# Rescheduling of the start-up phase: adapter-A take, expert-group flips and slots, and the first residual loads split over two DMA queues

A Trainium2 kernel in raw Bass, reviewed for correctness before it was run.

## The reference

~~~python
import numpy as np
import jax
import jax.numpy as jnp
def _softmax(x, axis=-1):
    return jax.nn.softmax(x, axis=axis)
def _gelu(x):
    return jax.nn.gelu(x, approximate=True)
def _silu(x):
    return jax.nn.silu(x)
def _sigmoid(x):
    return jax.nn.sigmoid(x)
def _layernorm(x, axis=-1, eps=1e-05):
    m = jnp.mean(x, axis=axis, keepdims=True)
    v = jnp.var(x, axis=axis, keepdims=True)
    return (x - m) / jnp.sqrt(v + eps)
def _scatter_add(tgt, idx, src, axis=0):
    return tgt.at[idx].add(src)
def _segment_sum(src, seg, n):
    return jax.ops.segment_sum(src, seg, n)
kernel_name = 'mk_adaln_ffn_d1_seqx_r2_bef02c'
def setup_inputs(seed: int=0):
    np.random.seed(seed)
    _w = jnp.asarray
    def _rec_inputs():
        import jax
        import jax.numpy as jnp
        _rk = jax.random.key(seed)
        x = -0.000125 + 0.9999 * jax.random.normal(jax.random.fold_in(_rk, 1), (8, 512, 2048), jnp.float32)
        _lenS = 512 - jax.random.randint(jax.random.fold_in(_rk, 7), (8,), 0, max(1, 512 // 4) + 1, jnp.int32)
        _lenS2 = 512 - jax.random.randint(jax.random.fold_in(_rk, 8), (8,), 0, max(1, 512 // 4) + 1, jnp.int32)
        itok_B_3_7 = jax.random.randint(jax.random.fold_in(_rk, 11), (8,), 3, 8, jnp.int32)
        return (x, itok_B_3_7)
    x, itok_B_3_7 = _rec_inputs()
    def _L0_cond_setup():
        import jax, jax.numpy as jnp
        import numpy as np
        RANK = 16
        ALPHA = 16.0
        SCALING = ALPHA / RANK
        N_ADAPTERS = 8
        IN_F = 2048
        OUT_F = 2048
        BATCH = 4
        SEQ = 1024
        key = jax.random.key(seed)
        kx, ka, kb, ki = jax.random.split(key, 4)
        x = jax.random.normal(kx, (BATCH, SEQ, IN_F), dtype=jnp.float32)
        A = jax.random.normal(ka, (N_ADAPTERS, OUT_F, RANK), dtype=jnp.float32) * 0.02
        B = jax.random.normal(kb, (N_ADAPTERS, RANK, IN_F), dtype=jnp.float32) * 0.02
        adapter_ids = jax.random.randint(ki, (BATCH,), 0, N_ADAPTERS, dtype=jnp.int32)
        return {'x': x, 'A': A, 'B': B, 'adapter_ids': adapter_ids}
    _L0_cond_all = _L0_cond_setup()
    _L0_cond_in = {k: v for k, v in _L0_cond_all.items() if k in ('A', 'B')}
    del _L0_cond_all
    def _L0_ffn_setup():
        import jax, jax.numpy as jnp
        import numpy as np
        TOP_K = 2
        SCALING = 32.0 / 64.0
        key = jax.random.key(seed)
        ks = jax.random.split(key, 6)
        Bsz, S, Din, Dout, R, E = (4, 1024, 2048, 2048, 64, 16)
        x = jax.random.normal(ks[0], (Bsz, S, Din), dtype=jnp.float32)
        base_w = jax.random.normal(ks[1], (Dout, Din), dtype=jnp.float32) * 0.02
        base_b = jax.random.normal(ks[2], (Dout,), dtype=jnp.float32) * 0.02
        A = jax.random.normal(ks[3], (R, Din), dtype=jnp.float32) * (1.0 / np.sqrt(Din))
        B = jax.random.normal(ks[4], (E, Dout, R), dtype=jnp.float32) * 0.02
        router_w = jax.random.normal(ks[5], (E, Din), dtype=jnp.float32) * 0.02
        return {'x': x, 'base_w': base_w, 'base_b': base_b, 'A': A, 'B': B, 'router_w': router_w}
    _L0_ffn_all = _L0_ffn_setup()
    _L0_ffn_in = {k: v for k, v in _L0_ffn_all.items() if k in ('base_w', 'base_b', 'A', 'B', 'router_w')}
    del _L0_ffn_all
    return {'x': x, 'itok_B_3_7': itok_B_3_7, 'L0_cond_A': _L0_cond_in['A'], 'L0_cond_B': _L0_cond_in['B'], 'L0_ffn_base_w': _L0_ffn_in['base_w'], 'L0_ffn_base_b': _L0_ffn_in['base_b'], 'L0_ffn_A': _L0_ffn_in['A'], 'L0_ffn_B': _L0_ffn_in['B'], 'L0_ffn_router_w': _L0_ffn_in['router_w']}
def reference(x, itok_B_3_7, L0_cond_A, L0_cond_B, L0_ffn_base_w, L0_ffn_base_b, L0_ffn_A, L0_ffn_B, L0_ffn_router_w):
    import jax
    import jax.numpy as jnp
    def _L0_cond_ref(x, A, B, adapter_ids):
        import jax, jax.numpy as jnp
        import numpy as np
        RANK = 16
        ALPHA = 16.0
        SCALING = ALPHA / RANK
        N_ADAPTERS = 8
        IN_F = 2048
        OUT_F = 2048
        BATCH = 4
        SEQ = 1024
        B_sel = B[adapter_ids]
        A_sel = A[adapter_ids]
        Bx = jnp.einsum('bni,bri->bnr', x, B_sel)
        out = jnp.einsum('bnr,bor->bno', Bx, A_sel)
        return out * SCALING
    def _L0_ffn_ref(x, base_w, base_b, A, B, router_w):
        import jax, jax.numpy as jnp
        import numpy as np
        TOP_K = 2
        SCALING = 32.0 / 64.0
        base_out = jnp.einsum('bsi,oi->bso', x, base_w) + base_b
        res_hidden = jnp.einsum('bsi,ri->bsr', x, A)
        logits = jnp.einsum('bsi,ei->bse', x, router_w)
        probs = jax.nn.softmax(logits, axis=-1)
        topw, topi = jax.lax.top_k(probs, TOP_K)
        topw = topw / (jnp.sum(topw, axis=-1, keepdims=True) + 1e-06)
        num_experts = B.shape[0]
        combine = jnp.sum(jax.nn.one_hot(topi, num_experts, dtype=x.dtype) * topw[..., None], axis=-2)
        delta = jnp.einsum('bse,bsr,eor->bso', combine, res_hidden, B)
        return base_out + delta * SCALING
    x = x + _L0_ffn_ref(_L0_cond_ref(x, L0_cond_A, L0_cond_B, itok_B_3_7), L0_ffn_base_w, L0_ffn_base_b, L0_ffn_A, L0_ffn_B, L0_ffn_router_w)
    return x
_drawn_inputs = setup_inputs
def setup_inputs(seed=0):
    import zlib
    import numpy as np
    out = dict(_drawn_inputs(seed))
    spreads = {}
    factors = {'L0_ffn_base_b': 2.768, 'L0_ffn_A': 8.0, 'L0_ffn_B': 8.0, 'L0_ffn_router_w': 8.0}
    for name, (base, spread) in spreads.items():
        noise = np.random.default_rng([zlib.crc32(name.encode()), seed]).standard_normal(out[name].shape)
        drawn = base * np.exp(spread * noise) if base else spread * noise
        out[name] = jnp.asarray(drawn.astype(out[name].dtype))
    for name, factor in factors.items():
        out[name] = (out[name] * factor).astype(out[name].dtype)
    return out
~~~

## The kernel before

This version passed the check below.

~~~python
from contextlib import ExitStack
import concourse.bass as bass
from concourse import mybir
F32 = mybir.dt.float32
F32R = mybir.dt.float32r
I32 = mybir.dt.int32
U32 = mybir.dt.uint32
ALU = mybir.AluOpType
ACT = mybir.ActivationFunctionType
AX = mybir.AxisListType
P = 128
BANK = 512
RING = 8
XRING = 8
def adaln_ffn(nc, x, itok, cond_A, cond_B, base_w, base_b, ffn_A, ffn_B, router_w, out):
    NB, T, D = x.shape
    NAD, _, RK = cond_A.shape
    E, O, R = ffn_B.shape
    NT = T // P
    NC = D // BANK
    KD = D // P
    KC = KD // NC
    OC = O // BANK
    EH = E // 2
    NP = E // 2
    MT = OC * NT
    assert T == BANK and NB * RK == P and NAD * RK == P and 2 * R == P and EH * RK == P and D == O
    W_GROUPS = O // (NT * P)
    PIECES = 2 * W_GROUPS
    NW = PIECES * KD
    TB_R, TB = 2 * RK, 3 * RK
    SQ = 32
    RS = (R + E + SQ - 1) // SQ
    NQ = P // SQ
    XD = D // NQ // 2
    BK = 2 * RK
    ET = BANK // P
    EG = 4
    GROUPS = E // EG * OC
    PER_C = E // EG
    WB = 4
    WN = BANK // 2
    x_v = x.rearrange("b (t p) d -> b p t d", p=P)
    out_v = out.rearrange("b (t p) d -> b p t d", p=P)
    w_q = base_w.rearrange("(g t l) (q d) -> g q l t d", t=WN // SQ, l=SQ, q=NQ)
    bexp_v = ffn_B.rearrange("(i a q) (c p t) r -> c q i p a (t r)", q=2, a=EG, c=OC, t=ET)
    condb_v = cond_B.rearrange("n k d -> (n k) d").rearrange("(t l) (q d) -> q l t d", l=SQ, q=NQ)
    ffna_v = ffn_A.rearrange("(t l) (q d) -> q l t d", l=SQ, q=NQ)
    x_0 = x[0].rearrange("(t l) (q d) -> q l t d", l=SQ, q=NQ)
    x_q = x.rearrange("b (t l) (q g d) -> b g q l t d", l=SQ, q=NQ, g=2)
    condA_q = cond_A.rearrange("n (p r) k -> p n (r k)", p=P)
    with ExitStack() as ctx:
        def sb(name, shape, dt=F32):
            return ctx.enter_context(nc.sbuf_tensor(name, shape, dt))
        def sem(name):
            return ctx.enter_context(nc.semaphore(name))
        def f32(ap):
            return ap.bitcast(F32)
        g_dram = nc.dram_tensor("g_hilo", (2, P, O), F32, kind="Internal").ap()
        xbuf = [sb(f"xbuf{q}", [P, NT, D]) for q in range(2)]
        xres = xbuf[1]
        xquad = xbuf[0][:, :, :].rearrange("p t d -> p (t d)").rearrange("p (g t d) -> p g t d", g=2, d=XD)
        bexpT = sb("bexpT", [P, OC, NP, BANK])
        with (nc.sbuf_tensor("early", [P, 2, RING, WN], F32) as early,
              nc.sbuf_tensor("early_u", [P, 2, 2, EG, ET * R], F32) as early_u):
            wT = early[:, 0, :, :]
            e_early = [early_u[:, q, l, :, :] for q, l in ((1, 0), (1, 1), (0, 1))]
            a_t = early[:, 1, :, :].rearrange("p l o -> p (l o)").rearrange("p (s m) -> p s m", s=KD)
        h_r = sb("h_r", [P, 2, 2, 2, BANK], F32R)
        u_r = sb("u_r", [P, 2, 2, 2, T], F32R)
        sbx_r = sb("sbx_r", [P, 2, T], F32R)
        gm_r = sb("gm_r", [P, O], F32R)
        xT = sb("xT", [P, XRING, T])
        bT = sb("bT", [P, KD, NB // 2, BK])
        table = sb("table", [P, NB, TB])
        cur = sb("cur", [P, 2, TB])
        tmp = sb("tmp", [P, 2, T])
        bxp = tmp[:, 0, :]
        bx = sb("bx", [P, T])
        ident = sb("ident", [P, P])
        spread = sb("spread", [P, 2, P])
        pick = sb("pick", [P, 2, RK])
        mask = sb("mask", [P, 2])
        iota_e = sb("iota_e", [P, E])
        tok = sb("tok", [1, NB], I32)
        mx = sb("mx", [P, NT])
        ex = sb("ex", [P, NT, E])
        ssum = sb("ssum", [P, NT])
        rs = sb("rs", [P, NT])
        top = sb("top", [P, NT, 8])
        sel = xT[:, 0, 0:NT * 2 * E].rearrange("p (t k e) -> p t k e", t=NT, k=2)
        comb = xT[:, 1, 0:NT * E].rearrange("p (t e) -> p t e", t=NT)
        wt2 = xT[:, 1, 128:128 + 2 * NT].rearrange("p (t k) -> p t k", t=NT)
        topf = xT[:, 1, 256:256 + 2 * NT].rearrange("p (t k) -> p t k", t=NT)
        topi = xT[:, 1, 384:384 + 8 * NT].bitcast(U32).rearrange("p (t k) -> p t k", t=NT)
        combk = xT[:, 2:4, :].rearrange("p a (t e k) -> p (a t) e k", e=E, k=RK)
        flat = bexpT[:, :, :, :].rearrange("p c a o -> p (c a o)")
        def carve(at, n):
            return flat[:, at:at + n]
        conda_q = carve(0, D).rearrange("p (n f) -> p n f", n=NAD)
        condb_q = carve(D, D).rearrange("p (t d) -> p t d", t=P // SQ)
        ffna_q = carve(2 * D, RS * BANK).rearrange("p (t d) -> p t d", t=RS)
        ffnaT = carve(3 * D, KD * RS * SQ).rearrange("p (s m) -> p s m", s=KD)
        xquad0 = carve(4 * D, 4 * D).rearrange("p (t d) -> p t d", d=BANK)
        e_in = e_early + [xT[:, XRING // 2:XRING // 2 + 2, :].rearrange("p a t -> p (a t)")
                          .rearrange("p (a m) -> p a m", a=EG)]
        w_in = [xbuf[b][:, :, :].rearrange("p t d -> p (t d)").rearrange("p (h t d) -> p h t d", h=2, d=BANK)[:, h]
                for b, h in ((1, 0), (1, 1), (0, 0), (0, 1))]
        bias_n = xT[:, XRING // 2:, :].rearrange("p a t -> p (a t)")
        bT_all = xT[:, 0:XRING // 2, :].rearrange("p a t -> p (a t)").rearrange("p (j n k) -> p j n k", n=NAD, k=RK)
        grT = tmp[0:E, :, :].rearrange("e a t -> e (a t)").rearrange("e (b g k) -> e b g k", b=NB, k=RK)
        g_out = [f32(u_r[:, 0, 0, :, :]), tmp[:, :, :]] * (W_GROUPS // 2)
        ps = ctx.enter_context(nc.psum_tensor("ps", [P, 8, BANK], F32))
        HB, ACC, MISC, BXB = 2, 4, 6, 7
        s_const, s_idn, s_masks, s_iota = sem("const"), sem("idn"), sem("masks"), sem("iota")
        s_tok, s_conda, s_condb, s_small, s_bias = sem("tok"), sem("conda"), sem("condb"), sem("small"), sem("bias")
        s_load = [[sem(f"w_loaded{k}_half{h}") for k in range(WB)] for h in range(2)]
        s_ein = [sem(f"expert_in{k}") for k in range(4)]
        s_ef, s_ec = sem("experts_flipped"), sem("experts_copied")
        s_store = [sem(f"store{c}") for c in range(OC)]
        s_xres = [sem(f"xres{c}") for c in range(NC)]
        s_x0 = [sem(f"x0_loaded_half{h}") for h in range(2)]
        s_xquad = [sem(f"xquad{g}") for g in range(2)]
        s_gst, s_gm = sem("g_stored"), [sem(f"gm{c}") for c in range(NC)]
        s_biashi, s_biaslo = sem("bias_hi"), sem("bias_lo")
        s_a = sem("a_copied")
        s_wt, s_wmm = sem("w_transposed"), sem("w_used")
        s_ghi, s_glo = sem("g_hi"), sem("g_lo")
        s_fat, s_bT, s_bsel = sem("ffna_transposed"), sem("b_transposed"), sem("b_selected")
        s_sm, s_grs, s_sel, s_table = sem("ga_gr"), sem("gr_copied"), sem("gr_spread"), sem("table_done")
        s_cur = sem("cur")
        s_xe, s_bxq = sem("x_transposed"), sem("bx_products")
        s_bxp, s_lg, s_rep, s_bx = sem("bx_partial"), sem("logits"), sem("bx_spread"), sem("bx_copied")
        s_lm, s_exp, s_comb, s_ct = sem("logits_minus_max"), sem("exp"), sem("comb"), sem("comb_transposed")
        s_combk = sem("comb_by_k")
        s_up, s_uhi, s_ulo = sem("u_product"), sem("u_hi"), sem("u_lo")
        s_sbhi, s_sblo = sem("sb_hi"), sem("sb_lo")
        s_h, s_hhi, s_hlo = sem("h_done"), sem("h_hi"), sem("h_lo")
        s_acc, s_out = sem("tile_done"), sem("tile_added")
        s_dve, s_gate = sem("dve_chain"), sem("dve_gate")
        DVE_PER_FRONT = 17
        def need(eng, s, v):
            if v > 0:
                eng.wait_ge(s, v)
        class Batch:
            def __init__(self, n):
                self.n, self.half, self.q = n, n // 2, n % 2
        def batches(step):
            for n in range(NB):
                step(Batch(n), Batch(n + 1) if n + 1 < NB else None)
        def is_last(f):
            return f.n + 1 >= NB
        X_AT = {82 + 3 * j // 2: j for j in range(KD)}
        BX_AFTER = {90: 4, 101: 8}
        SLOT_AT = {103: 8, 106: 9, 109: 10, 112: 11, 115: 12, 119: 13, 123: 14}
        SLOT_LAG = 4
        GA_AFTER, SEL_AFTER = 42, 48
        AT_AT, BT_AT, FA_AT, GA_AT, SEL_AT = 6, 24, 40, 46, 54
        H_AFTER = 122
        E_AT = {30: 0, 50: 1, 62: 2, 74: 3, 82: 4, 88: 5, 92: 6, 97: 7, 102: 8, 107: 9, 112: 10, 118: 11}
        E_LATE = {1: 12, 2: 13, 5: 14, 6: 15}
        E_SLOT = (0, 1, 2, 0, 1, 2, 0, 1, 2, 0, 1, 3, 0, 3, 1, 0)
        E_FRESH, EIN_AT = 11, 103
        PIECE_AT, X0_AT = {26: 5, 51: 6, 63: 7}, 31
        GLO_AT = 40
        XRES_AT, XQ_AT = 96, 110
        EB = 0
        def e_where(g):
            return g // PER_C, g // 2 % 2, g % 2
        def e_users(g):
            return [k for k in range(g) if E_SLOT[k] == E_SLOT[g]]
        def e_next(g):
            return [k for k in range(g + 1, GROUPS) if E_SLOT[k] == E_SLOT[g]][:1]
        def load_experts(eng, g, h):
            c, q, i = e_where(g)
            if e_users(g):
                eng.wait_ge(s_ef, e_users(g)[-1] + 1)
            elif g == E_FRESH:
                eng.wait_ge(s_bxq, KD)
            half = slice(h * (P // 2), (h + 1) * (P // 2))
            eng.dma_start(e_in[E_SLOT[g]][half], bexp_v[c, q, i, half]).then_inc(s_ein[E_SLOT[g]], 16)
        def load_small(eng, qs):
            for q in qs:
                eng.dma_start(ffna_q[q * SQ:(q + 1) * SQ, 0:R // SQ, :], ffna_v[q]).then_inc(s_small, 16)
                eng.dma_start(ffna_q[q * SQ:q * SQ + E, R // SQ, :], router_w[:, q * BANK:(q + 1) * BANK])\
                   .then_inc(s_small, 16)
        def load_cond_b(eng, qs):
            for q in qs:
                eng.dma_start(condb_q[q * SQ:(q + 1) * SQ], condb_v[q]).then_inc(s_condb, 16)
        T_AT = {m: (2 * m, 2 * m + 1) for m in range(8)}
        BX_BEFORE = {4: range(0, 8), 8: range(8, 16)}
        REFILL_AT = {4: 0, 8: 1}
        H_LO_AT = 1
        BXP_AT = 8
        SPREAD_AT, MAX_AT, EXP_AT, TOP_AT, COMB_AT, COMBK_AT = 9, 9, 9, 10, 11, 12
        CT_AT = UP_AT = {13: 0, 14: 1}
        def load_xquad(eng, b, g, qs):
            for q in qs:
                eng.dma_start(xquad[q * SQ:(q + 1) * SQ, g], x_q[b, g, q]).then_inc(s_xquad[g], 16)
        def load_x0(eng, qs):
            for q in qs:
                eng.dma_start(xquad0[q * SQ:(q + 1) * SQ], x_0[q]).then_inc(s_x0[q // 2], 16)
        def load_w(eng, n, qs):
            need(eng, s_wt, (n - WB + 1) * KD)
            for q in qs:
                eng.dma_start(w_in[n % WB][q * SQ:(q + 1) * SQ], w_q[n, q]).then_inc(s_load[q // 2][n % WB], 16)
        def load_xres(eng, b, c):
            eng.dma_start(xres[:, :, c * BANK:(c + 1) * BANK],
                          x_v[b, :, :, c * BANK:(c + 1) * BANK]).then_inc(s_xres[c], 16)
        def xquad_free(eng, f, g):
            eng.wait_ge(s_xe, f.n * KD + (g + 1) * KD // 2)
        def load_cond_a(eng, h):
            half = slice(h * (P // 2), (h + 1) * (P // 2))
            eng.dma_start(conda_q[half], condA_q[half]).then_inc(s_conda, 16)
        def adapter(eng, b):
            return eng.value_load(tok[0:1, b:b + 1], min_val=0, max_val=NAD - 1)
        block = ctx.enter_context(nc.Block())
        @block.sync
        def _(sp):
            def store_g(g):
                sp.wait_ge(s_glo, g + 1)
                sp.dma_start(g_dram[:, :, g * BANK:(g + 1) * BANK].rearrange("l p o -> p l o"),
                             g_out[g]).then_inc(s_gst, 16)
            def load_gm(b, c):
                for rep in range(2):
                    for l in range(2):
                        row = (2 * rep + l) * RK
                        sp.dma_start(f32(gm_r[row:row + RK, c * BANK:(c + 1) * BANK]),
                                     g_dram[l, b * RK:(b + 1) * RK, c * BANK:(c + 1) * BANK]).then_inc(s_gm[c], 16)
            load_w(sp, 0, (0, 1))
            load_cond_a(sp, 0)
            for row in (64, 96):
                sp.dma_start(bias_n[row:row + 1, :], base_b.rearrange("(a o) -> a o", a=1)).then_inc(s_bias, 16)
            load_w(sp, 1, (0, 1))
            load_cond_b(sp, (0, 1))
            load_w(sp, 2, (0, 1))
            sp.wait_ge(s_const, 1)
            load_small(sp, (0, 1))
            load_experts(sp, 0, 0)
            load_w(sp, 3, (0, 1))
            load_experts(sp, 1, 0)
            load_w(sp, 4, (0, 1))
            load_experts(sp, 2, 0)
            load_w(sp, 5, (0, 1))
            load_experts(sp, 3, 0)
            load_x0(sp, (0, 1))
            store_g(0)
            load_experts(sp, 4, 0)
            load_w(sp, 6, (0, 1))
            load_experts(sp, 5, 0)
            load_w(sp, 7, (0, 1))
            store_g(1)
            for g in range(6, 9):
                load_experts(sp, g, 0)
            sp.wait_ge(s_wt, 6 * KD)
            for c in range(0, OC, 2):
                load_xres(sp, 0, c)
            load_experts(sp, 9, 0)
            sp.wait_ge(s_gst, 32)
            for c in range(2):
                load_gm(0, c)
            load_experts(sp, 10, 0)
            load_experts(sp, 11, 0)
            store_g(2)
            load_experts(sp, 12, 0)
            sp.wait_ge(s_wt, 7 * KD)
            load_xquad(sp, 1, 0, (0, 1))
            sp.wait_ge(s_gst, 48)
            load_gm(0, 2)
            load_experts(sp, 13, 0)
            load_experts(sp, 14, 0)
            sp.wait_ge(s_wt, 8 * KD)
            load_xquad(sp, 1, 1, (0, 1))
            store_g(3)
            sp.wait_ge(s_gst, 64)
            load_gm(0, 3)
            load_experts(sp, 15, 0)
            def step(b, f):
                for c in range(OC):
                    if f is None and c == OC - 1:
                        for t in range(NT):
                            sp.wait_ge(s_out, b.n * MT + NT * c + t + 1)
                            sp.dma_start(out_v[b.n, :, t, c * BANK:(c + 1) * BANK],
                                         xres[:, t, c * BANK:(c + 1) * BANK]).then_inc(s_store[c], 16)
                        continue
                    if f is not None and c < 2 and not is_last(f):
                        xquad_free(sp, f, c)
                        load_xquad(sp, f.n + 1, c, range(0, NQ // 2))
                    sp.wait_ge(s_out, b.n * MT + NT * (c + 1))
                    sp.dma_start(out_v[b.n, :, :, c * BANK:(c + 1) * BANK],
                                 xres[:, :, c * BANK:(c + 1) * BANK]).then_inc(s_store[c], 16)
                    if f is None:
                        continue
                    load_gm(f.n, c)
                    if c > 0:
                        reload(b, f, c - 1)
                if f is not None:
                    reload(b, f, OC - 1)
            def reload(b, f, c):
                sp.wait_ge(s_store[c], b.n * 16 + 16)
                load_xres(sp, f.n, c)
            batches(step)
            for c in range(OC):
                sp.wait_ge(s_store[c], 16 * NB + (16 * (NT - 1) if c == OC - 1 else 0))
        @block.gpsimd
        def _(pool):
            pool.memset(ffna_q[:, R // SQ, :], 0.0).then_inc(s_const, 1)
            pool.wait_ge(s_const, 1)
            pool.memset(ident[:, :], 0.0).then_inc(s_idn, 1)
            pool.wait_ge(s_idn, 1)
            pool.affine_select(out=ident[:, :], in_=ident[:, :], compare_op=ALU.not_equal, fill=1.0, base=0,
                               pattern=[[-1, P]], channel_multiplier=1).then_inc(s_idn, 1)
            fills = [(f32(gm_r[64:P, :]), 0.0), (table[:, :, :], 0.0), (f32(sbx_r[64:P, :, :]), 1.0)]
            pool.wait_ge(s_idn, 2)
            for n, (where, value) in enumerate(fills):
                pool.memset(where, value).then_inc(s_const, 1)
                pool.wait_ge(s_const, n + 2)
            pool.iota(iota_e[:, :], [[1, E]], base=0, channel_multiplier=0,
                      allow_small_or_imprecise_dtypes=True).then_inc(s_iota, 1)
            pool.wait_ge(s_iota, 1)
            pool.wait_ge(s_tok, 16)
            ids = [adapter(pool, b) for b in range(NB)]
            pool.wait_ge(s_a, NB)
            pool.wait_ge(s_bias, 32)
            for n, row in enumerate((64, 96)):
                pool.tensor_copy(gm_r[row:row + 1, :], bias_n[row:row + 1, :]).then_inc(s_biashi, 1)
                pool.wait_ge(s_biashi, n + 1)
            pool.tensor_tensor(gm_r[96:97, :], bias_n[96:97, :], f32(gm_r[96:97, :]), ALU.subtract)\
                .then_inc(s_biaslo, 1)
            pool.wait_ge(s_bT, KC)
            pool.wait_ge(s_biaslo, 1)
            for b in range(NB):
                pool.tensor_copy(bT[:, :, b // 2, b % 2 * RK:(b % 2 + 1) * RK],
                                 bT_all[:, :, bass.ds(ids[b], 1), :].rearrange("p j n k -> p j (n k)"))\
                    .then_inc(s_bsel, 1)
            def front(f):
                pool.wait_ge(s_table, 4)
                need(pool, s_h, (f.n - 1) * 2 * OC)
                need(pool, s_lg, f.n - 1)
                pool.tensor_copy(cur[:, f.q, :], table[:, f.n, :]).then_inc(s_cur, 1)
                pool.wait_ge(s_cur, f.n + 1)
                pool.wait_ge(s_sbhi, f.n + 1)
                pool.tensor_tensor(sbx_r[32:64, f.q, :], bx[32:64, :], f32(sbx_r[32:64, f.q, :]), ALU.subtract)\
                    .then_inc(s_sblo, 1)
                pool.wait_ge(s_sblo, f.n + 1)
                if f.n == 0:
                    pool.wait_ge(s_ef, E_FRESH)
                for h in range(2):
                    pool.wait_ge(s_uhi, f.n * 2 + h + 1)
                    pool.tensor_tensor(u_r[:, f.q, 1, h, :], tmp[:, h, :], f32(u_r[:, f.q, 0, h, :]),
                                       ALU.subtract).then_inc(s_ulo, 1)
            pool.wait_ge(s_biaslo, 1)
            front(Batch(0))
            def step(b, f):
                if f is not None:
                    front(f)
            batches(step)
        @block.scalar
        def _(act):
            def copy(dst, src):
                return act.activation(dst, src, ACT.Copy)
            act.dma_start(tok[:, :], itok.rearrange("(a b) -> a b", a=1)).then_inc(s_tok, 16)
            load_w(act, 0, (2, 3))
            load_cond_a(act, 1)
            load_w(act, 1, (2, 3))
            load_cond_b(act, (2, 3))
            load_w(act, 2, (2, 3))
            act.wait_ge(s_const, 1)
            load_small(act, (2, 3))
            load_experts(act, 0, 1)
            load_w(act, 3, (2, 3))
            load_experts(act, 1, 1)
            load_w(act, 4, (2, 3))
            load_experts(act, 2, 1)
            act.wait_ge(s_idn, 2)
            act.activation(mx[:, 0:1], ident[:, 0:1], ACT.Copy)
            def copy_experts(g):
                act.wait_ge(s_ef, g + 1)
                for k in e_next(g):
                    load_experts(act, k, 1)
                for at, there, count in ((0, s_a, NB), (0, s_bT, KC), (1, s_fat, 2), (1, s_sm, 1),
                                         (2, s_xe, KD)):
                    if g == PER_C * at:
                        act.wait_ge(there, count)
                c, q, i = e_where(g)
                src = ps[:, EB:EB + 2, :].rearrange("p b o -> p (b o)")\
                    .rearrange("p (a h m) -> p a m h", a=EG, h=2)
                dst = bexpT[q * R:(q + 1) * R, c, i * EG:(i + 1) * EG, :].rearrange("r a (m h l) -> r l a m h", h=2, l=2)
                for l in range(2):
                    ins = copy(dst[:, l], src[l * R:(l + 1) * R])
                ins.then_inc(s_ec, 1)
            def last_g_hi():
                g = W_GROUPS - 1
                act.wait_ge(s_wmm, NW)
                act.wait_ge(s_ulo, 2)
                copy(g_out[g][:, 0, :].bitcast(F32R), ps[:, ACC + g % 2, :]).then_inc(s_ghi, 1)
            def h_hi(b, c):
                for h in range(2):
                    act.wait_ge(s_h, (b.n * OC + c) * 2 + h + 1)
                    if h == 0:
                        need(act, s_acc, (b.n * OC + c - 1) * NT)
                    copy(h_r[:, c % 2, 0, h, :], ps[:, HB + h, :]).then_inc(s_hhi, 1)
            def slot(f, m, refill=True):
                if refill and m in REFILL_AT and not is_last(f):
                    xquad_free(act, f, REFILL_AT[m])
                    load_xquad(act, f.n + 1, REFILL_AT[m], range(NQ // 2, NQ))
                if m == BXP_AT:
                    act.wait_ge(s_bxq, f.n * KD + KD)
                    if f.n < 2:
                        act.wait_ge(s_gst, 16 * W_GROUPS if f.n == 1 else 32)
                    need(act, s_ulo, f.n * 2)
                    copy(bxp, ps[:, BXB, :]).then_inc(s_bxp, 1)
                if m == EXP_AT:
                    act.wait_ge(s_lm, f.n + 1)
                    act.activation(ex[:, :, :], ex[:, :, :], ACT.Exp).then_inc(s_exp, 1)
                if m == SPREAD_AT:
                    act.wait_ge(s_rep, f.n + 1)
                    need(act, s_up, f.n * 2)
                    need(act, s_sblo, f.n)
                    copy(bx[:, :], ps[:, BXB, :]).then_inc(s_bx, 1)
                    act.wait_ge(s_bx, f.n + 1)
                    need(act, s_acc, (f.n - 1) * MT)
                    copy(sbx_r[0:64, f.q, :], bx[0:64, :]).then_inc(s_sbhi, 1)
                if m == COMBK_AT:
                    act.wait_ge(s_comb, f.n + 1)
                    for a in range(2):
                        copy(combk[:, 2 * a:2 * a + 2].rearrange("p t e k -> p (t e) k"),
                             comb[:, 2 * a:2 * a + 2].rearrange("p t e -> p (t e)").unsqueeze(2)
                             .to_broadcast([P, 2 * E, RK])).then_inc(s_combk, 1)
                if m in UP_AT:
                    h = UP_AT[m]
                    act.wait_ge(s_up, f.n * 2 + h + 1)
                    if f.n == 1:
                        act.wait_ge(s_ef, GROUPS)
                    copy(u_r[:, f.q, 0, h, :], tmp[:, h, :]).then_inc(s_uhi, 1)
            first = Batch(0)
            for n in range(NW):
                if n in PIECE_AT:
                    load_w(act, PIECE_AT[n], (2, 3))
                if n == X0_AT:
                    load_x0(act, (2, 3))
                if n == EIN_AT:
                    load_experts(act, E_FRESH, 1)
                if n == XRES_AT:
                    act.wait_ge(s_wt, 6 * KD)
                    for c in range(1, OC, 2):
                        load_xres(act, 0, c)
                if n == XQ_AT:
                    act.wait_ge(s_wt, 7 * KD)
                    load_xquad(act, 1, 0, (2, 3))
                if n in E_AT:
                    copy_experts(E_AT[n])
                if n in SLOT_AT:
                    if SLOT_AT[n] in UP_AT:
                        act.wait_ge(s_gst, 16 * (W_GROUPS - 1))
                    slot(first, SLOT_AT[n], False)
            act.wait_ge(s_wmm, NW)
            h_hi(first, 0)
            last_g_hi()
            act.wait_ge(s_wt, NW)
            load_xquad(act, 1, 1, (2, 3))
            def step(b, f):
                for c in range(OC):
                    for t in range(NT):
                        if t == H_LO_AT:
                            if c < OC - 1:
                                h_hi(b, c + 1)
                            elif f is not None:
                                h_hi(f, 0)
                        if b.n == 0 and c * NT + t in E_LATE:
                            copy_experts(E_LATE[c * NT + t])
                        if f is not None:
                            slot(f, c * NT + t)
            batches(step)
        @block.vector
        def _(dve):
            dve.wait_ge(s_idn, 2)
            dve.tensor_reduce(pick[:, :, :].rearrange("p q k -> p (q k)"),
                              ident[:, :].rearrange("p (g c) -> p c g", c=2 * RK), AX.X, ALU.add)\
               .then_inc(s_masks, 1)
            dve.wait_ge(s_masks, 1)
            dve.tensor_reduce(mask[:, :], pick[:, :, :], AX.X, ALU.add).then_inc(s_masks, 1)
            for q in range(2):
                dve.tensor_copy(spread[:, q, :].rearrange("p (g k) -> p g k", k=RK),
                                pick[:, q, :].unsqueeze(1).to_broadcast([P, P // RK, RK])).then_inc(s_masks, 1)
            dve.wait_ge(s_tok, 16)
            ids = [adapter(dve, b) for b in range(NB)]
            def take_a():
                dve.wait_ge(s_conda, 32)
                for b in range(NB):
                    dve.tensor_copy(a_t[:, :, b * RK:(b + 1) * RK],
                                    conda_q[:, bass.ds(ids[b], 1), :].rearrange("p n (r k) -> p (n r) k", k=RK))\
                       .then_inc(s_a, 1)
            def ffna_transposes():
                dve.wait_ge(s_small, 2 * NQ * 16)
                by_r = ffna_q.rearrange("p t (l r) -> p r t l", l=SQ)
                to_r = ffnaT.rearrange("p r (t l) -> p r t l", l=SQ)
                for h in range(2):
                    part = slice(h * KD // 2, (h + 1) * KD // 2)
                    dve.transpose(to_r[:, part], by_r[:, part]).then_inc(s_fat, 1)
            def w_transpose(n):
                g, s = n // KD, n % KD
                if s == 0:
                    for half in range(2):
                        dve.wait_ge(s_load[half][g % WB], (g // WB + 1) * NQ // 2 * 16)
                need(dve, s_wmm, n - RING + 1)
                if n == 0:
                    dve.wait_ge(s_const, 1)
                src = w_in[g % WB].rearrange("p t (l r) -> p r t l", l=SQ)[:, s]
                dve.transpose(wT[:, n % RING, :].rearrange("p (t l) -> p t l", l=SQ), src).then_inc(s_wt, 1)
            def b_transposes():
                dve.wait_ge(s_condb, 16 * NQ)
                for i in range(KC):
                    dve.transpose(bT_all[:, 4 * i:4 * i + 4, :, :].rearrange("p j n k -> p j (n k)")
                                  .rearrange("p j (t l) -> p j t l", l=SQ),
                                  condb_q[:, :, i * P:(i + 1) * P].rearrange("p t (j l) -> p j t l", l=SQ))\
                       .then_inc(s_bT, 1)
            def take_ga():
                dve.wait_ge(s_const, 3)
                dve.wait_ge(s_sm, 1)
                ga = ps[:, MISC, 0:P].rearrange("p (b k) -> p b k", b=NB)
                for n in range(2):
                    dve.tensor_scalar(table[n * R:(n + 1) * R, :, n * RK:(n + 1) * RK],
                                      ga[0:R], 0.5, None, ALU.mult).then_inc(s_table, 1)
                dve.tensor_copy(grT, ps[R:R + E, MISC, 0:P].rearrange("p (b k) -> p b k", b=NB).unsqueeze(2)
                                .to_broadcast([E, NB, P // RK, RK])).then_inc(s_grs, 1)
            def take_sel():
                dve.wait_ge(s_sel, 1)
                by_q = ps[:, MISC, P:P + NB * E].rearrange("p (h q e) -> p q h e", q=2, e=E)
                to_q = table[:, :, TB_R:TB_R + E].rearrange("p (h q) e -> p q h e", q=2)
                for q in range(2):
                    dve.tensor_scalar(to_q[:, q], by_q[:, q], mask[:, q:q + 1], None, ALU.mult)\
                       .then_inc(s_table, 1)
            def take_g(g):
                dve.wait_ge(s_wmm, (g + 1) * 2 * KD)
                need(dve, s_gst, 16 * (g - 1))
                dve.tensor_copy(g_out[g][:, 0, :].bitcast(F32R), ps[:, ACC + g % 2, :]).then_inc(s_ghi, 1)
                g_lo(g)
            def g_lo(g):
                dve.wait_ge(s_ghi, g + 1)
                dve.tensor_tensor(g_out[g][:, 1, :].bitcast(F32R), ps[:, ACC + g % 2, :], g_out[g][:, 0, :],
                                  ALU.subtract).then_inc(s_glo, 1)
            def h_lo(b, c):
                for h in range(2):
                    dve.wait_ge(s_hhi, (b.n * OC + c) * 2 + h + 1)
                    dve.tensor_tensor(h_r[:, c % 2, 1, h, :], ps[:, HB + h, :], f32(h_r[:, c % 2, 0, h, :]),
                                      ALU.subtract).then_inc(s_hlo, 1)
            def x_transpose(f, j):
                g, i = j // (KD // 2), j % (KD // 2)
                if f.n == 0:
                    src = xquad0[:, :, j * SQ:(j + 1) * SQ]
                    if j == 0:
                        for half in range(2):
                            dve.wait_ge(s_x0[half], NQ // 2 * 16)
                else:
                    src = xquad[:, g, :, i * SQ:(i + 1) * SQ]
                    if i == 0:
                        dve.wait_ge(s_xquad[g], f.n * NQ * 16)
                if j == 0:
                    need(dve, s_ct, f.n * 2)
                if f.n == 1 and j == XRING // 2:
                    dve.wait_ge(s_ef, max(g for g in range(GROUPS) if E_SLOT[g] == E_SLOT[E_FRESH]) + 1)
                need(dve, s_bxq, f.n * KD + j - XRING + 1)
                dve.transpose(xT[:, j % XRING, :].rearrange("p (t l) -> p t l", l=SQ), src).then_inc(s_xe, 1)
            def slot(f, m, x_too=True):
                base = f.n * DVE_PER_FRONT
                at = {MAX_AT: 0, TOP_AT: 1, COMB_AT: 10}.get(m, 0)
                count = [at]
                def link(ins):
                    count[0] += 1
                    return ins.then_inc(s_dve, 1)
                def after(n=None):
                    dve.wait_ge(s_dve, base + (count[0] if n is None else n))
                def wide(ap):
                    return ap.unsqueeze(2).to_broadcast([P, NT, E])
                for j in T_AT.get(m, ()) if x_too else ():
                    x_transpose(f, j)
                if m == MAX_AT:
                    dve.wait_ge(s_lg, f.n + 1)
                    lg = ps[:, MISC, 0:NT * E].rearrange("p (t e) -> p t e", t=NT)
                    link(dve.tensor_reduce(mx[:, :], lg, AX.X, ALU.max))
                    after()
                    dve.tensor_tensor(ex[:, :, :], lg, wide(mx[:, :]), ALU.subtract).then_inc(s_lm, 1)
                if m == TOP_AT:
                    dve.wait_ge(s_exp, f.n + 1)
                    link(dve.tensor_reduce(ssum[:, :], ex[:, :, :], AX.X, ALU.add))
                    after()
                    link(dve.reciprocal(rs[:, :], ssum[:, :]))
                    after()
                    link(dve.tensor_tensor(ex[:, :, :], ex[:, :, :], wide(rs[:, :]), ALU.mult))
                    after()
                    dve.sem_inc(s_gate, 1)
                    for t in range(NT):
                        link(dve.max(top[:, t, :], ex[:, t, :]))
                    after()
                    dve.sem_inc(s_gate, 1)
                    for t in range(NT):
                        ins = dve.max_index(topi[:, t, :], top[:, t, :], ex[:, t, :])
                        if t == NT - 1:
                            link(ins)
                    link(dve.scalar_tensor_tensor(out=rs[:, :], in0=top[:, :, 0], scalar=1e-6, in1=top[:, :, 1],
                                                  op0=ALU.add, op1=ALU.add))
                if m == COMB_AT:
                    after()
                    link(dve.reciprocal(ssum[:, :], rs[:, :]))
                    link(dve.tensor_copy(topf[:, :, :], topi[:, :, 0:2]))
                    after()
                    link(dve.tensor_tensor(wt2[:, :, :], top[:, :, 0:2],
                                           ssum[:, :].unsqueeze(2).to_broadcast([P, NT, 2]), ALU.mult))
                    iota_w = iota_e[:, :].unsqueeze(1).to_broadcast([P, NT, E])
                    for k in range(2):
                        link(dve.tensor_tensor(sel[:, :, k, :], iota_w, wide(topf[:, :, k]), ALU.is_equal))
                    after()
                    for k in range(2):
                        link(dve.tensor_tensor(sel[:, :, k, :], sel[:, :, k, :], wide(wt2[:, :, k]), ALU.mult))
                    after()
                    dve.tensor_tensor(comb[:, :, :], sel[:, :, 0, :], sel[:, :, 1, :], ALU.add).then_inc(s_comb, 1)
                if m in UP_AT:
                    h = UP_AT[m]
                    dve.wait_ge(s_ct, f.n * 2 + h + 1)
                    dve.wait_ge(s_bx, f.n + 1)
                    need(dve, s_ulo, f.n * 2 - 2 + h + 1)
                    dve.tensor_tensor(tmp[:, h, :], ps[:, (MISC, BXB)[h], :], bx[:, :], ALU.mult).then_inc(s_up, 1)
            first = Batch(0)
            for n in range(NW):
                w_transpose(n)
                if n == AT_AT:
                    take_a()
                if n == BT_AT:
                    b_transposes()
                if n == FA_AT:
                    ffna_transposes()
                if n == GA_AT:
                    take_ga()
                if n == SEL_AT:
                    take_sel()
                if n in X_AT:
                    j = X_AT[n]
                    if j == 0:
                        dve.wait_ge(s_bsel, NB)
                    if j == XRING // 2:
                        dve.wait_ge(s_biaslo, 1)
                    x_transpose(first, j)
                if n >= GLO_AT and n % (2 * KD) == GLO_AT % (2 * KD):
                    take_g(n // (2 * KD) - 1)
                if n - SLOT_LAG in SLOT_AT:
                    slot(first, SLOT_AT[n - SLOT_LAG], False)
            h_lo(first, 0)
            g_lo(W_GROUPS - 1)
            def step(b, f):
                for c in range(OC):
                    for t in range(NT):
                        m = c * NT + t
                        if t == H_LO_AT:
                            if c < OC - 1:
                                h_lo(b, c + 1)
                            elif f is not None:
                                h_lo(f, 0)
                        if f is not None and m == MT - 1:
                            slot(f, m)
                        dve.wait_ge(s_acc, b.n * MT + m + 1)
                        if t == 0:
                            dve.wait_ge(s_xres[c], b.n * 16 + 16)
                        xs = xres[:, t, c * BANK:(c + 1) * BANK]
                        dve.tensor_tensor(xs, ps[:, ACC + t % 2, :], xs, ALU.add).then_inc(s_out, 1)
                        if f is not None and m < MT - 1:
                            slot(f, m)
            batches(step)
        @block.tensor
        def _(pe):
            pe.wait_ge(s_idn, 2)
            def flip(bank, at, src, n=P):
                return pe.transpose(ps[:, bank, at:at + n], src, ident[0:n, 0:n])
            def w_product(n):
                g, s = n // KD, n % KD
                if n == 0:
                    pe.wait_ge(s_a, NB)
                if s == 0:
                    need(pe, s_glo, g // 2 - 1)
                pe.wait_ge(s_wt, n + 1)
                pe.matmul(ps[:, ACC + g // 2 % 2, g % 2 * WN:(g % 2 + 1) * WN], a_t[:, s, :], wT[:, n % RING, :],
                          start=(s == 0), stop=(s == KD - 1)).then_inc(s_wmm, 1)
            def expert_flips(g):
                pe.wait_ge(s_ein[E_SLOT[g]], 32 * (len(e_users(g)) + 1))
                need(pe, s_ec, g)
                for k in range(2 * EG):
                    ins = flip(EB + k // 4, k % 4 * P, e_in[E_SLOT[g]][:, k // 2, k % 2 * P:(k % 2 + 1) * P])
                ins.then_inc(s_ef, 1)
            def ga_products():
                pe.wait_ge(s_fat, 2)
                for s in range(KD):
                    ins = pe.matmul(ps[0:R + E, MISC, 0:P], ffnaT[:, s, 0:R + E], a_t[:, s, :], start=(s == 0),
                                    stop=(s == KD - 1))
                ins.then_inc(s_sm, 1)
            def sel_products():
                pe.wait_ge(s_grs, 1)
                for b in range(NB):
                    ins = pe.matmul(ps[:, MISC, P + b * E:P + (b + 1) * E], grT[:, b].rearrange("e g k -> e (g k)"),
                                    ident[0:E, 0:E], start=True, stop=True)
                ins.then_inc(s_sel, 1)
            def h_products(b, c):
                pe.wait_ge(s_cur, b.n + 1)
                if b.n == 0:
                    pe.wait_ge(s_ec, PER_C * (c + 1))
                for h in range(2):
                    need(pe, s_hlo, (b.n * OC + c - 1) * 2 + h + 1)
                    for j in range(4):
                        ins = pe.matmul(ps[32 * j:32 * j + 32, HB + h, :], cur[:, b.q, 0:2 * RK],
                                        bexpT[:, c, 4 * h + j, :], start=True, stop=True)
                    ins.then_inc(s_h, 1)
            def tile_products(b, c, t):
                m = c * NT + t
                acc = ps[:, ACC + t % 2, :]
                if m == 0:
                    pe.wait_ge(s_ulo, b.n * 2 + 2)
                    pe.wait_ge(s_sblo, b.n + 1)
                if t == 0:
                    pe.wait_ge(s_gm[c], b.n * 64 + 64)
                    pe.wait_ge(s_hlo, (b.n * OC + c) * 2 + 2)
                if b.n == 0 and m == 1:
                    pe.wait_ge(s_glo, W_GROUPS)
                need(pe, s_out, b.n * MT + m - 1)
                tok_t = slice(t * P, (t + 1) * P)
                for h in range(2):
                    hi, lo = h_r[:, c % 2, 0, h, :], h_r[:, c % 2, 1, h, :]
                    pe.matmul(acc, u_r[:, b.q, 0, h, tok_t], hi, start=(h == 0), stop=False)
                    pe.matmul(acc, u_r[:, b.q, 0, h, tok_t], lo, start=False, stop=False)
                    pe.matmul(acc, u_r[:, b.q, 1, h, tok_t], hi, start=False, stop=False)
                pe.matmul(acc, sbx_r[:, b.q, tok_t], gm_r[:, c * BANK:(c + 1) * BANK], start=False, stop=True)\
                  .then_inc(s_acc, 1)
            def bx_products(f, m):
                for j in BX_BEFORE.get(m, ()):
                    if j == 0:
                        need(pe, s_up, f.n * 2)
                        pe.wait_ge(s_bsel, NB)
                    pe.wait_ge(s_xe, f.n * KD + j + 1)
                    at = j % NQ * SQ
                    pe.matmul(ps[at:at + BK, BXB, :], bT[:, j, f.half, :], xT[:, j % XRING, :],
                              start=(j < NQ), stop=(j >= KD - NQ)).then_inc(s_bxq, 1)
            def slot(f, m):
                if m == SPREAD_AT:
                    pe.wait_ge(s_bxp, f.n + 1)
                    pe.wait_ge(s_cur, f.n + 1)
                    for t in range(NT):
                        ins = pe.matmul(ps[:, MISC, t * E:(t + 1) * E], bxp[:, t * P:(t + 1) * P],
                                        cur[:, f.q, TB_R:TB_R + E], start=True, stop=True)
                    ins.then_inc(s_lg, 1)
                    pe.matmul(ps[:, BXB, :], spread[:, f.q, :], bxp,
                              start=True, stop=True).then_inc(s_rep, 1)
                if m in CT_AT:
                    h = CT_AT[m]
                    pe.wait_ge(s_combk, f.n * 2 + 2)
                    if h == 1:
                        pe.wait_ge(s_bx, f.n + 1)
                    for t in range(NT):
                        w = combk[:, t, h * EH:(h + 1) * EH, :].rearrange("p e k -> p (e k)")
                        ins = flip((MISC, BXB)[h], t * P, w)
                    ins.then_inc(s_ct, 1)
            pe.wait_ge(s_masks, 4)
            first = Batch(0)
            for n in range(NW):
                if n in E_AT:
                    expert_flips(E_AT[n])
                w_product(n)
                if n == GA_AFTER:
                    ga_products()
                if n == SEL_AFTER:
                    sel_products()
                if n in BX_AFTER:
                    bx_products(first, BX_AFTER[n])
                if n in SLOT_AT:
                    slot(first, SLOT_AT[n])
                if n == H_AFTER:
                    h_products(first, 0)
            def step(b, f):
                for c in range(OC):
                    if c < OC - 1:
                        h_products(b, c + 1)
                    elif f is not None:
                        h_products(f, 0)
                    if f is not None:
                        bx_products(f, c * NT)
                    for t in range(NT):
                        tile_products(b, c, t)
                        if b.n == 0 and c * NT + t in E_LATE:
                            expert_flips(E_LATE[c * NT + t])
                        if f is not None:
                            slot(f, c * NT + t)
            batches(step)
_INS = ["x", "itok_B_3_7", "L0_cond_A", "L0_cond_B", "L0_ffn_base_w", "L0_ffn_base_b", "L0_ffn_A", "L0_ffn_B",
        "L0_ffn_router_w"]
def kernel(**inputs):
    import numpy as np
    import concourse.bacc as bacc
    from concourse.bass_utils import run_bass_kernel_spmd
    nc = bacc.Bacc("TRN2", target_bir_lowering=False, num_devices=1)
    arrays, args = {}, []
    for name in _INS:
        a = np.ascontiguousarray(inputs[name])
        arrays[f"in_{name}"] = a
        args.append(nc.dram_tensor(f"in_{name}", a.shape, mybir.dt.from_np(a.dtype), kind="ExternalInput").ap())
    shape = inputs["x"].shape
    args.append(nc.dram_tensor("out_0", shape, F32, kind="ExternalOutput").ap())
    adaln_ffn(nc, *args)
    r = run_bass_kernel_spmd(nc, [arrays], core_ids=[0])
    return r.results[0]["out_0"]
~~~

## The change

The change shortens the start of the kernel. The adapter A rows are loaded before the first weight piece and gathered right after the first weight transpose. Two expert groups move out of the crowded end of the weight loop into the first tiles of batch 0, with slots reassigned so that only group 11 uses the fresh slot in `xT`. The first residual load is cut into partition halves issued from the sync and scalar queues and spread over the loop, and the wait on `s_xres` rises to match.

~~~diff
--- before.py
+++ after.py
@@ -154,17 +154,17 @@
         BX_AFTER = {90: 4, 101: 8}
         SLOT_AT = {103: 8, 106: 9, 109: 10, 112: 11, 115: 12, 119: 13, 123: 14}
         SLOT_LAG = 4
         GA_AFTER, SEL_AFTER = 42, 48
-        AT_AT, BT_AT, FA_AT, GA_AT, SEL_AT = 6, 24, 40, 46, 54
+        AT_AT, BT_AT, FA_AT, GA_AT, SEL_AT = 0, 24, 40, 46, 54
         H_AFTER = 122
-        E_AT = {30: 0, 50: 1, 62: 2, 74: 3, 82: 4, 88: 5, 92: 6, 97: 7, 102: 8, 107: 9, 112: 10, 118: 11}
-        E_LATE = {1: 12, 2: 13, 5: 14, 6: 15}
-        E_SLOT = (0, 1, 2, 0, 1, 2, 0, 1, 2, 0, 1, 3, 0, 3, 1, 0)
-        E_FRESH, EIN_AT = 11, 103
+        E_AT = {30: 0, 50: 1, 62: 2, 74: 3, 82: 4, 88: 5, 92: 6, 99: 7, 107: 8, 116: 9}
+        E_LATE = {0: 10, 1: 11, 2: 12, 3: 13, 5: 14, 6: 15}
+        E_SLOT = (0, 1, 2, 0, 1, 2, 0, 1, 2, 0, 1, 3, 0, 1, 0, 1)
+        E_FRESH, EIN_AT = 11, 104
         PIECE_AT, X0_AT = {26: 5, 51: 6, 63: 7}, 31
         GLO_AT = 40
-        XRES_AT, XQ_AT = 96, 110
+        XRES_AT, XQ_AT = {96: 0, 109: 1, 118: 2}, 113
         EB = 0
         def e_where(g):
             return g // PER_C, g // 2 % 2, g % 2
         def e_users(g):
@@ -206,8 +206,12 @@
                 eng.dma_start(w_in[n % WB][q * SQ:(q + 1) * SQ], w_q[n, q]).then_inc(s_load[q // 2][n % WB], 16)
         def load_xres(eng, b, c):
             eng.dma_start(xres[:, :, c * BANK:(c + 1) * BANK],
                           x_v[b, :, :, c * BANK:(c + 1) * BANK]).then_inc(s_xres[c], 16)
+        def load_first_xres(eng, c, h):
+            half = slice(h * (P // 2), (h + 1) * (P // 2))
+            eng.dma_start(xres[half, :, c * BANK:(c + 1) * BANK],
+                          x_v[0, half, :, c * BANK:(c + 1) * BANK]).then_inc(s_xres[c], 16)
         def xquad_free(eng, f, g):
             eng.wait_ge(s_xe, f.n * KD + (g + 1) * KD // 2)
         def load_cond_a(eng, h):
             half = slice(h * (P // 2), (h + 1) * (P // 2))
@@ -226,10 +230,10 @@
                     for l in range(2):
                         row = (2 * rep + l) * RK
                         sp.dma_start(f32(gm_r[row:row + RK, c * BANK:(c + 1) * BANK]),
                                      g_dram[l, b * RK:(b + 1) * RK, c * BANK:(c + 1) * BANK]).then_inc(s_gm[c], 16)
+            load_cond_a(sp, 0)
             load_w(sp, 0, (0, 1))
-            load_cond_a(sp, 0)
             for row in (64, 96):
                 sp.dma_start(bias_n[row:row + 1, :], base_b.rearrange("(a o) -> a o", a=1)).then_inc(s_bias, 16)
             load_w(sp, 1, (0, 1))
             load_cond_b(sp, (0, 1))
@@ -251,28 +255,30 @@
             load_w(sp, 7, (0, 1))
             store_g(1)
             for g in range(6, 9):
                 load_experts(sp, g, 0)
+            load_experts(sp, 9, 0)
             sp.wait_ge(s_wt, 6 * KD)
-            for c in range(0, OC, 2):
-                load_xres(sp, 0, c)
-            load_experts(sp, 9, 0)
+            load_first_xres(sp, 0, 0)
+            load_experts(sp, 10, 0)
             sp.wait_ge(s_gst, 32)
             for c in range(2):
                 load_gm(0, c)
-            load_experts(sp, 10, 0)
+            store_g(2)
             load_experts(sp, 11, 0)
-            store_g(2)
-            load_experts(sp, 12, 0)
+            load_first_xres(sp, 1, 0)
             sp.wait_ge(s_wt, 7 * KD)
             load_xquad(sp, 1, 0, (0, 1))
+            load_experts(sp, 12, 0)
+            load_first_xres(sp, 2, 0)
             sp.wait_ge(s_gst, 48)
             load_gm(0, 2)
-            load_experts(sp, 13, 0)
-            load_experts(sp, 14, 0)
             sp.wait_ge(s_wt, 8 * KD)
             load_xquad(sp, 1, 1, (0, 1))
             store_g(3)
+            load_experts(sp, 13, 0)
+            load_first_xres(sp, 3, 0)
+            load_experts(sp, 14, 0)
             sp.wait_ge(s_gst, 64)
             load_gm(0, 3)
             load_experts(sp, 15, 0)
             def step(b, f):
@@ -359,10 +365,10 @@
         def _(act):
             def copy(dst, src):
                 return act.activation(dst, src, ACT.Copy)
             act.dma_start(tok[:, :], itok.rearrange("(a b) -> a b", a=1)).then_inc(s_tok, 16)
+            load_cond_a(act, 1)
             load_w(act, 0, (2, 3))
-            load_cond_a(act, 1)
             load_w(act, 1, (2, 3))
             load_cond_b(act, (2, 3))
             load_w(act, 2, (2, 3))
             act.wait_ge(s_const, 1)
@@ -440,12 +446,11 @@
                 if n == X0_AT:
                     load_x0(act, (2, 3))
                 if n == EIN_AT:
                     load_experts(act, E_FRESH, 1)
-                if n == XRES_AT:
+                if n in XRES_AT:
                     act.wait_ge(s_wt, 6 * KD)
-                    for c in range(1, OC, 2):
-                        load_xres(act, 0, c)
+                    load_first_xres(act, XRES_AT[n], 1)
                 if n == XQ_AT:
                     act.wait_ge(s_wt, 7 * KD)
                     load_xquad(act, 1, 0, (2, 3))
                 if n in E_AT:
@@ -458,8 +463,9 @@
             h_hi(first, 0)
             last_g_hi()
             act.wait_ge(s_wt, NW)
             load_xquad(act, 1, 1, (2, 3))
+            load_first_xres(act, 3, 1)
             def step(b, f):
                 for c in range(OC):
                     for t in range(NT):
                         if t == H_LO_AT:
@@ -659,9 +665,9 @@
                         if f is not None and m == MT - 1:
                             slot(f, m)
                         dve.wait_ge(s_acc, b.n * MT + m + 1)
                         if t == 0:
-                            dve.wait_ge(s_xres[c], b.n * 16 + 16)
+                            dve.wait_ge(s_xres[c], b.n * 16 + 32)
                         xs = xres[:, t, c * BANK:(c + 1) * BANK]
                         dve.tensor_tensor(xs, ps[:, ACC + t % 2, :], xs, ALU.add).then_inc(s_out, 1)
                         if f is not None and m < MT - 1:
                             slot(f, m)
~~~

## The check

The check is the build for the chip, then a run in the instruction-level simulator with its race detector on. The run must end, and the outputs must be finite and agree with the reference within bounds. The ways it can end:

A. it passes
B. a data race: two accesses to the same memory (SBUF, PSUM or DRAM) that nothing orders, a PSUM bank conflict among them
C. a semaphore race: a wait that different increments can meet, or an increment or clear that is not ordered with a wait and can change what the wait sees
D. deadlock or hang: instructions wait on each other for ever, whether the build finds the cycle, the simulator stops, or the run times out
E. NaN or inf turns up in an output or on the way
F. wrong values: finite, but they differ from the reference by more than the check allows
G. a read of memory that was never written or still holds another tile's data, or an access out of bounds
H. the build refuses the kernel: no space, an operand or instruction that the hardware rules do not allow, or a check of the builder such as low-precision accumulation
I. the chip stops the program with an error

## The review, before the run

Sizes: NB=8, NT=4, OC=4, KD=16, NW=128, GROUPS=16, PER_C=4, MT=16.

**Residual loads.** `load_first_xres` runs once per half for each c. SP issues half 0 for c=0..3. ACT issues half 1 for c=0,1,2 at n=96, 109 and 118, and for c=3 after the loop. Each `s_xres[c]` reaches 32, and each `reload` adds 16. The wait `b.n * 16 + 32` therefore asks for the full total in every batch, so no partial count can meet it. `xres` is `xbuf[1]`, which holds weight pieces 0, 1, 4 and 5. Both queues wait for `s_wt` ≥ 96 first, so that overlay is safe.

**Early take of A.** `take_a` waits for `s_conda` ≥ 32 and writes `a_t`, which nothing used earlier. `w_product(0)` waits for `s_a`. Swapping the order of `load_cond_a` and `load_w` changes no count. Safe.

**Expert slots.** Slot 0 holds groups 0, 3, 6, 9, 12, 14. Slot 1 holds 1, 4, 7, 10, 13, 15. Slot 2 holds 2, 5, 8, and slot 3 holds 11. Each reload waits for the previous user's `s_ef`, and each flip waits for `32 * (len(e_users(g)) + 1)`. Slot 3 is `xT[:, 4:6]`; its load waits for `s_bxq` ≥ 16, and batch 1's transpose j=4 waits for `s_ef` ≥ 12. These are consistent.

**Carved regions of `bexpT`.** `copy_experts(8)`, now at n=107, waits for `s_xe` ≥ 16. DVE issues transpose 15 at n=104 and PE released its ring slot at n=90, so this completes.

**Batch 0's u_lo against the expert flips.** This place deserves the least trust. Slot 2 is the same memory as `u_r[:, 0, 1]`, so Pool's `front` guards its write with:

`if f.n == 0: pool.wait_ge(s_ef, E_FRESH)`

`E_FRESH` is still 11, so Pool needs eleven flips, groups 0 to 10. Only `expert_flips` increments `s_ef`, once per group. The new `E_AT` holds groups 0 to 9, the last at n=116, so `s_ef` is 10 when PE leaves the weight loop. Group 10 is now `E_LATE[0]`. In the PE step the order is `tile_products(b, c, t)`, then `expert_flips(E_LATE[c * NT + t])`.

For m=0, `tile_products` begins with `pe.wait_ge(s_ulo, b.n * 2 + 2)`, which is `s_ulo` ≥ 2. Pool makes both of those increments after its wait for `s_ef` ≥ 11. The cycle closes:

- PE waits for `s_ulo` ≥ 2 before tile 0 and cannot reach flip 10.
- Pool holds at `s_ef` ≥ 11 with the value at 10, so it never issues u_lo.

The other engines pile up behind this. ACT stops in `last_g_hi` at `act.wait_ge(s_ulo, 2)`. DVE stops in `g_lo(W_GROUPS - 1)`, which needs `s_ghi` ≥ 4 from ACT. SP stops in `store_g(3)`, which needs `s_glo` ≥ 4.

Nothing else increments `s_ef`, and PE issues in program order. Before the change, groups 10 and 11 were flipped at n=112 and 118, so the count reached 12 inside the loop and the guard was met. The memory hazard needs only group 8's flip, that is `s_ef` ≥ 9; the guard reuses the number of the fresh-slot group.

**Does anything fail sooner?** Up to that point PE reaches tile 0: `h_products(b, 1)` needs `s_ec` ≥ 8 (groups 0 to 7 are copied by n=99) and `s_hlo` from `h_lo(first, 0)`, which DVE issues before `g_lo`. ACT issues `h_hi(first, 0)` before `last_g_hi`. The transposes at slots 13 and 14 need `s_combk`, which does not depend on Pool's guard. ACT's wait for `s_gst` ≥ 48 is met by `store_g(2)`. No unordered access, new operand form or unwritten read was found on this path. Numerics and PSUM banks are unchanged.

Chances: A 2%, B 2%, C 1%, D 92%, E 0.5%, F 1%, G 1%, H 0.4%, I 0.1%.

Forecast: D.

## The result

The version deadlocked.

~~~text
DeadlockException: Deadlock detected!
simulate(): machine quiescent with 7 timeline(s) still parked — deadlock:
  core 0 I-138: parked on SemWait { wait: SyncWait { sync_type: semaphore, id: 146, ant_name: Some("g_lo"), wait_mode: sem_ge_imm, wait_value: Some(4), wait_reg: None }, receive_overhead_ns: 0 }
  core 0 I-1666: parked on SemWait { wait: SyncWait { sync_type: semaphore, id: 145, ant_name: Some("g_hi"), wait_mode: sem_ge_imm, wait_value: Some(4), wait_reg: None }, receive_overhead_ns: 7 }
  core 0 I-1668: parked on DeviceAcquire { device: Engine { engine: DVE, component: WAIT_STAGE }, role: OTHER, parts: DeviceParts { mask: 65535, mode: 0 } }
  core 0 I-3091: parked on SemWait { wait: SyncWait { sync_type: semaphore, id: 168, ant_name: Some("u_lo"), wait_mode: sem_ge_imm, wait_value: Some(2), wait_reg: None }, receive_overhead_ns: 12 }
  core 0 I-593: parked on SemWait { wait: SyncWait { sync_type: semaphore, id: 121, ant_name: Some("experts_flipped"), wait_mode: sem_ge_imm, wait_value: Some(11), wait_reg: None }, receive_overhead_ns: 8 }
  core 0 I-806: parked on SemWait { wait: SyncWait { sync_type: semaphore, id: 168, ant_name: Some("u_lo"), wait_mode: sem_ge_imm, wait_value: Some(2), wait_reg: None }, receive_overhead_ns: 8 }
  core 0 I-808: parked on DeviceAcquire { device: Engine { engine: Activation, component: WAIT_STAGE }, role: OTHER, parts: DeviceParts { mask: 65535, mode: 0 } }
  Core 0: PE waits for PL, PL waits for PE.
  Core 0: PE is stuck at I-3091 (EventSemaphore, just before kernel.py:732): u_lo (Sem168) is 0 and must be >= 2. PL I-594 (TensorTensor, kernel.py:356) would add 1, but comes 1 instruction after I-593, where PL is stuck; 15 more instructions would add to it.
  Core 0: PL is stuck at I-593 (EventSemaphore, just before kernel.py:356): experts_flipped (Sem121) is 10 and must be >= 11. PE I-3109 (Matmult, kernel.py:679) would add 1, but comes 17 instructions after I-3091, where PE is stuck; 5 more instructions would add to it.
  Core 0: SP is stuck at I-138 (DMACopy, kernel.py:226): g_lo (Sem146) is 3 and must be >= 4. DVE I-1666 (TensorTensor, kernel.py:547) would add 1, but DVE is stuck at it.
  Core 0: DVE is stuck at I-1666 (TensorTensor, kernel.py:547): g_hi (Sem145) is 3 and must be >= 4. ACT I-806 (Activation, kernel.py:367) would add 1, but ACT is stuck at it.
  Core 0: ACT is stuck at I-806 (Activation, kernel.py:367): u_lo (Sem168) is 0 and must be >= 2. PL I-594 (TensorTensor, kernel.py:356) would add 1, but comes 1 instruction after I-593, where PL is stuck; 15 more instructions would add to it.
~~~

## The repair

A later version passed the same check. Against the failing version:

~~~diff
--- before.py
+++ after.py
@@ -155,7 +155,7 @@
         SLOT_AT = {103: 8, 106: 9, 109: 10, 112: 11, 115: 12, 119: 13, 123: 14}
         SLOT_LAG = 4
         GA_AFTER, SEL_AFTER = 42, 48
-        AT_AT, BT_AT, FA_AT, GA_AT, SEL_AT = 0, 24, 40, 46, 54
+        BT_AT, FA_AT, GA_AT, SEL_AT = 24, 40, 46, 54
         H_AFTER = 122
         E_AT = {30: 0, 50: 1, 62: 2, 74: 3, 82: 4, 88: 5, 92: 6, 99: 7, 107: 8, 116: 9}
         E_LATE = {0: 10, 1: 11, 2: 12, 3: 13, 5: 14, 6: 15}
@@ -350,7 +350,7 @@
                     .then_inc(s_sblo, 1)
                 pool.wait_ge(s_sblo, f.n + 1)
                 if f.n == 0:
-                    pool.wait_ge(s_ef, E_FRESH)
+                    pool.wait_ge(s_ef, max(g for g in range(GROUPS) if E_SLOT[g] == 2) + 1)
                 for h in range(2):
                     pool.wait_ge(s_uhi, f.n * 2 + h + 1)
                     pool.tensor_tensor(u_r[:, f.q, 1, h, :], tmp[:, h, :], f32(u_r[:, f.q, 0, h, :]),
@@ -628,10 +628,9 @@
                     need(dve, s_ulo, f.n * 2 - 2 + h + 1)
                     dve.tensor_tensor(tmp[:, h, :], ps[:, (MISC, BXB)[h], :], bx[:, :], ALU.mult).then_inc(s_up, 1)
             first = Batch(0)
+            take_a()
             for n in range(NW):
                 w_transpose(n)
-                if n == AT_AT:
-                    take_a()
                 if n == BT_AT:
                     b_transposes()
                 if n == FA_AT:
~~~

## Which parts matter

Each of these was run through the same check:

- only the part of the repair at lines 353 to 353 (from `pool.wait_ge(s_ef, E_FRESH)`) of the failing version: passed the check
- only the part of the repair at lines 631 to 634 (from `for n in range(NW):`) of the failing version: deadlocked, as before

## Why

The fault is an old threshold that no longer fits the new schedule. In `front`, Pool holds back batch 0's low half of u with `if f.n == 0:` and `pool.wait_ge(s_ef, E_FRESH)`, where `E_FRESH` is 11. The semaphore `s_ef` rises once per expert group, at the end of `expert_flips`, and PE runs the groups in order. So the wait asks for groups 0 to 10.

Before the change, `E_AT` placed twelve groups inside the weight loop, with groups 10 and 11 at n=112 and n=118. The new `E_AT` ends with `116: 9`, and group 10 moved to `E_LATE = {0: 10, ...}`. PE therefore leaves the weight loop with `s_ef` at 10.

Code order on PE, batch 0, first tile: `h_products(b, c + 1)`, then `tile_products(b, c, t)`, then `expert_flips(E_LATE[c * NT + t])`. With m=0, `tile_products` starts with `pe.wait_ge(s_ulo, b.n * 2 + 2)`, which is `s_ulo` ≥ 2. The flip that would bring `s_ef` to 11 stands after that wait.

Code order on Pool: the wait on `s_ef`, then the two `tensor_tensor` instructions that increment `s_ulo`. The increments PE needs stand after the wait that PE's later flip must satisfy. PE waits for Pool at `s_ulo`, and Pool waits for PE at `s_ef`.

The tool shows these numbers. PE is stuck with "u_lo (Sem168) is 0 and must be >= 2". Pool is stuck with "experts_flipped (Sem121) is 10 and must be >= 11". After the next flip "5 more instructions would add to it", which makes six, the number of entries in the new `E_LATE`.

The other stuck engines follow from this cycle:
- ACT is at `act.wait_ge(s_ulo, 2)` in `last_g_hi`, before its one `s_ghi` increment, which would be the fourth in all (DVE's `take_g` made the first three).
- DVE is in `g_lo(W_GROUPS - 1)`, where "g_hi (Sem145) is 3 and must be >= 4".
- SP is in `store_g(3)`, where "g_lo (Sem146) is 3 and must be >= 4".

The two "DeviceAcquire" entries name the wait stages of DVE and ACT, both of which are stuck in the list above.

The repair replaces the threshold with `max(g for g in range(GROUPS) if E_SLOT[g] == 2) + 1`. Slot 2 holds groups 2, 5 and 8, so this is 9, and ten flips inside the loop meet it. The run with that line alone passed.

This is a cure. Pool's u_lo for batch 0 writes `u_r[:, 0, 1]`, and `u_r` takes the place of `early_u` after its `with` block. Slot 2 is `early_u[:, 0, 1]`, the same bytes. The ninth increment comes with the last flip of group 8, the last reader of that slot. Groups 9 and 10 use slots 0 and 1, so waiting for them protected nothing in the written region. The race detector was on in the run that passed.

Moving `take_a()` ahead of the weight loop has nothing to do with the fault: run alone, it deadlocked as before. Dropping `AT_AT` only removes the name which that move leaves unused; that hunk was not run alone.

The residual half loads and the `b.n * 16 + 32` wait stand unchanged in the version that passed. Putting group 10 back into `E_AT`, or a threshold of 10, might also break the cycle; neither was run. The runs say nothing about how either version performs.

## On a chip

The kernel would very likely hang on a chip too, since the cycle lies in the program's own waits and no other increment of `s_ef` or `s_ulo` can open it. The Trainium skill's page on debugging hangs names an unsatisfiable set of semaphore waits as a cause of kernel hangs, reported after the execution timeout. This rests on that page and the code; no chip run is shown.

## The review in hindsight

The review was right in letter and in cause. The deciding step was to count the entries of the new `E_AT`, note that "`s_ef` is 10 when PE leaves the weight loop", and then place group 10's flip against the wait at the head of `tile_products` in PE's program order. It did the same on Pool, with the `s_ef` wait ahead of both `s_ulo` increments, and that closed the cycle.

Its secondary stops in `last_g_hi`, `g_lo(W_GROUPS - 1)` and `store_g(3)` match the tool's list. It also saw that the hazard needs only `s_ef` ≥ 9, which is the value the repair's expression yields. It asked whether anything would fail sooner and walked the waits up to the first tile. The run with the threshold line alone passed, so its clearance of the residual loads, the early take of A and the slot reuse held up in that run. No real flaw shows in the reasoning.

## What to carry to other kernels

When work moves from before a point to after it, recount every semaphore it increments and look up every wait on that semaphore, including those on engines the change does not touch. For each wait, check that the increments it asks for stand in code order before anything that depends on the waiter. A threshold should be checked against the last user of the old contents of the buffer it protects; here a constant belonging to another slot was met under the old schedule and unreachable under the new one.
